# A change to a kernel

A Trainium2 kernel in raw Bass. Each change is traced through the code before it is run; then its result is given, and at the end why.

## The inputs

From the reference program:

~~~python
kernel_name = 'mk_audio_tower_d1_tok_aud1d1024_r4_7cfa3a'
~~~

The reference program's inputs, by name, type and shape:

~~~text
x: float32 [64, 2048]
L0_tok_W_h: float32 [32, 1024]
L0_tok_b_h: float32 [1024]
L0_tok_W_o: float32 [1024, 256]
L0_tok_b_o: float32 [256]
L0_tok_W_r: float32 [32, 256]
L0_tok_b_r: float32 [256]
L0_ffn_wqkv: float32 [2, 256, 1536]
L0_ffn_q_scale: float32 [2, 64]
L0_ffn_k_scale: float32 [2, 64]
L0_ffn_wo: float32 [2, 512, 256]
L0_ffn_ln_g: float32 [2, 256]
L0_ffn_ln_b: float32 [2, 256]
L0_ffn_w1: float32 [2, 256, 1364]
L0_ffn_b1: float32 [2, 1364]
L0_ffn_w2: float32 [2, 682, 256]
L0_ffn_b2: float32 [2, 256]
~~~

## The kernel

This version passes the check below. Parts that the changes do not touch are left out, as marked.

~~~python
from contextlib import ExitStack
import numpy as np
import concourse.bass as bass
from concourse import mybir
F32 = mybir.dt.float32
F32R = mybir.dt.float32r
BF16 = mybir.dt.bfloat16
ALU = mybir.AluOpType
ACT = mybir.ActivationFunctionType
AX_X = mybir.AxisListType.X
P = 128
ROWS, LENGTH = 64, 2048
PATCH = 16
TOKENS = LENGTH // PATCH
D = 256
# ... lines 16 to 18 left out
IH, IHD = 16, 16
HEADS, HD = 8, 64
# ... lines 21 to 28 left out
GROUP = 4
GROUPS = ROWS // GROUP
# ... lines 31 to 33 left out
MASKED = -1e30
def need(eng, sem, n):
    if not isinstance(n, int) or n > 0:
        eng.wait_ge(sem, n)
# ... lines 38 to 42 left out
    def sb(self, name, shape, dt=F32):
        return self.ctx.enter_context(self.nc.sbuf_tensor(f"{self.stage}_{name}", shape, dt))
# ... lines 45 to 55 left out
        "ident": m.sb("ident", [P, P]),
        "ident_b": m.sb("ident_b", [P, P], BF16),
        "causal": m.sb("causal", [P, 4, P], BF16),
        "banks": m.psum("banks", [P, 8, 512]),
        "neg_half": m.sb("neg_half", [P, IH]),
    }
def split(dve, hi, lo, src, count, n):
    dve.tensor_copy(hi, src).then_inc(count, 1)
    dve.wait_ge(count, n + 1)
    dve.tensor_tensor(lo, src, hi.bitcast(F32), ALU.subtract).then_inc(count, 1)
def min_int(n, bound):
    return min(n, bound) if isinstance(n, int) else n
# ... lines 68 to 79 left out
def front(nc, c, weights, tables, x, W_h, b_h, W_o, b_o, W_r, b_r, h_out, n_out):
    NW = MID + D
    ROWS_W = 2 * PATCH + 2
    W = 2 * IHD
    OUT, STAT, CENT, SCORE, WEIGH, TURN, DONE, STORE = 8, 9, 10, 11, 12, 13, 14, 15
    with ExitStack() as ctx:
# ... lines 86 to 89 left out
        wo_hi = m.sb("wo_tok_hi", [P, KM, D], F32R)
        wo_lo = m.sb("wo_tok_lo", [P, KM, D], F32R)
# ... lines 92 to 94 left out
        h = m.sb("h", [P, 8, D])
        idle = m.sb("idle", [P, 1])
        n = Memory(nc, ctx, "ident")
# ... lines 98 to 100 left out
        eps = n.sb("eps", [P, 1])
        zero = n.sb("zero", [P, 1])
        var = n.sb("var", [P, 1])
# ... lines 104 to 113 stand in the diff
        att = n.sb("att", [P, 2, IH, IHD])
        h2 = n.sb("h2", [P, 4, D])
        stats2 = n.sb("stats2", [P, 6])
# ... lines 117 to 121 left out
        n2 = n.sb("n2", [P, 4, D])
        with ExitStack() as only_start:
# ... lines 124 to 127 left out
            wo = ms.sb("wo_tok", [P, KM, D])
            wo_half = ms.sb("wo_half", [P, KM, D])
# ... lines 130 to 133 left out
        ps_turn = banks[:, 4].rearrange("p (j n) -> p j n", n=P)
        ps_five = banks[:, 5]
        ps_out = ps_five.rearrange("p (h d) -> p h d", d=W)
        ps_hid = banks[:, 6]
        ps_h = banks[:, 7, 0:D]
# ... lines 139 to 144 left out
        cleared, made, pads, sel_made = [m.sem(k) for k in ("cleared", "made", "pads", "sel_made")]
# ... lines 146 to 153 left out
        with nc.Block() as block:
            @block.sync
            def _(sp):
# ... lines 157 to 164 left out
                for done, row, src in ((1, 0, w_in_hi[0:PATCH]), (1, 2 * PATCH, w_in_hi[:]), (2, PATCH, w_in_lo[0:PATCH]),
                                       (2, 2 * PATCH + ROWS_W, w_in_lo[PATCH:ROWS_W])):
                    sp.wait_ge(win_split, done)
                    sp.dma_start(w_stack[row:row + src.shape[0], :].bitcast(F32), src.bitcast(F32)).then_inc(stacked, 16)
# ... lines 169 to 187 left out
            def _(pool):
                pool.memset(c["ident"][:], 0.0).then_inc(cleared, 1)
                pool.memset(x_stack[:].bitcast(F32), 1.0).then_inc(ones_set, 1)
                pool.wait_ge(cleared, 1)
                pool.affine_select(out=c["ident"][:], in_=c["ident"][:], compare_op=ALU.not_equal, fill=1.0, base=0,
                                   pattern=[[-1, P]], channel_multiplier=1).then_inc(made, 1)
                pool.memset(v1[:], 1.0).then_inc(pads, 1)
                pool.memset(top[:], 0.0).then_inc(pads, 1)
                pool.memset(eps[:], EPS).then_inc(pads, 1)
                pool.memset(zero[:], 0.0).then_inc(pads, 1)
                for ap, value in ((centre[:], -1.0 / TOKENS), (sel[:], 0.0), (c["ident_b"][:], 0.0),
                                  (c["causal"][:], 0.0), (c["neg_half"][:], -0.5)):
                    pool.memset(ap, value).then_inc(cleared, 1)
                pool.wait_ge(cleared, 6)
                pool.affine_select(out=centre[:], in_=centre[:], compare_op=ALU.not_equal, fill=1.0 - 1.0 / TOKENS,
                                   base=0, pattern=[[-1, P]], channel_multiplier=1).then_inc(pads, 1)
                for k in range(4):
                    pool.affine_select(out=sel[:], in_=sel[:], compare_op=ALU.not_equal, fill=-1.0, base=-W * k,
                                       pattern=[[-1, 4], [0, P]], channel_multiplier=1).then_inc(sel_made, 1)
# ... lines 207 to 214 stand in the diff
                pool.wait_ge(pads, 5)
                def cast(t, i, u, half):
# ... lines 217 to 220 left out
                    pool.tensor_tensor(idle[:], zero[:], zero[:], ALU.add)
                    pool.tensor_copy(hid_hi[:, slot, k], hid[:, half]).then_inc(hi_done, 1)
                    need(pool, hi_done, b + 1)
                    pool.tensor_tensor(hid_lo[:, slot, k], hid[:, half], hid_hi[:, slot, k].bitcast(F32),
                                       ALU.subtract).then_inc(lo_done, 1)
                def body(t, i, u, on):
                    if on(5):
                        cast(t - 1, i + (u - 1) // 8, (u - 1) % 8, 1)
                    if on(DONE):
# ... lines 230 to 232 left out
                        pool.tensor_tensor(h2[:, slot], att[:, slot % 2].rearrange("p h d -> p (h d)"),
                                           h[:, (u - DONE) % 8], ALU.add).then_inc(s["h2_done"], 1)
                    if on(STAT):
# ... lines 236 to 238 left out
                        pool.tensor_tensor(var[:], mv[:, slot, 1:2], eps[:], ALU.add).then_inc(s["eps"], 1)
                        need(pool, s["eps"], b + 1)
                        need(pool, s["norm"], b - 3)
                        pool.tensor_tensor(rstd[:, slot:slot + 1], var[:], c["neg_half"][:, 0:1], ALU.pow
                                           ).then_inc(s["rstd"], 1)
                    if on(4):
                        cast(t, i, u, 0)
                    if on(DONE):
# ... lines 247 to 249 left out
                        pool.tensor_tensor(var2[:], mv2[:, slot, 1:2], eps[:], ALU.add).then_inc(s["eps2"], 1)
                        need(pool, s["eps2"], b + 1)
                        need(pool, s["n2_done"], b - 3)
                        pool.tensor_tensor(rstd2[:, slot:slot + 1], var2[:], c["neg_half"][:, 0:1], ALU.pow
                                           ).then_inc(s["rstd2"], 1)
# ... lines 255 to 267 left out
            def _(act):
                act.wait_ge(wo_in, 16)
                act.activation(wo_half[:], wo[:], ACT.Copy, scale=0.5).then_inc(wo_halved, 1)
# ... lines 271 to 275 left out
                def body(t, i, u, on):
                    if on(STAT):
# ... lines 278 to 280 left out
                        act.activation(h[:, (u - STAT) % 8], ps_h, ACT.Copy).then_inc(h_done, 1)
# ... lines 282 to 287 left out
                    if on(CENT):
# ... lines 289 to 291 left out
                        act.activation(cT[:, (u - CENT) % 2], ps_turn, ACT.Copy).then_inc(s["cT_ready"], 1)
                    if on(0) and u % 4 == 3:
# ... lines 294 to 296 left out
                        act.activation(xT[:, u // 4], ps_hid[0:STACK], ACT.Copy).then_inc(xT_ready, 1)
                    if on(SCORE):
# ... lines 299 to 301 left out
                        act.activation(topT[:], ps_turn[:, 0], ACT.Copy).then_inc(s["mT_ready"], 1)
                    if on(4):
                        tanh(t, 0)
                    if on(SCORE):
                        for g in range(2):
                            need(act, s["shifted"], b + 1)
                            need(act, s["outT_ps"], b - 1)
                            act.activation(E[:, (u - SCORE) % 2, 2 * g:2 * g + 2], ps_S[:, 2 * g:2 * g + 2], ACT.Exp
                                           ).then_inc(s["exp_done"], 1)
                    if on(4):
                        tanh(t, 1)
                    if on(WEIGH):
# ... lines 314 to 316 left out
                        act.activation(outT[:], ps_turn, ACT.Copy).then_inc(s["outT_ready"], 1)
                run_eights(act, ROWS, STORE, body)
            @block.vector
            def _(dve):
# ... lines 321 to 330 left out
                def body(t, i, u, on):
                    if isinstance(t, int) and t == 2:
                        dve.wait_ge(wo_halved, 1)
                        split(dve, wo_hi[:], wo_lo[:], wo_half[:], wo_split, 0)
                        dve.wait_ge(pads, 5)
# ... lines 336 to 366 left out
                    if on(0) and u % 4 == 1:
# ... lines 368 to 373 left out
                        dve.tensor_tensor(x_stack[:, slot, :, 2 * PATCH:3 * PATCH], x_tok[:, slot],
                                          x_stack[:, slot, :, 0:PATCH].bitcast(F32), ALU.subtract).then_inc(x_lo, 1)
                    if on(4):
                        silu(t, 0)
                    if on(STAT):
# ... lines 379 to 381 left out
                        dve.tensor_scalar(v1[:, slot, :, 0:IHD],
                                          h[:, (u - STAT) % 8].rearrange("p (h d) -> p h d", d=IHD), mv[:, slot, 0:1],
                                          rstd[:, slot:slot + 1], ALU.subtract, ALU.mult).then_inc(s["norm"], 1)
# ... lines 385 to 395 left out
            def _(pe):
                pe.wait_ge(made, 1)
# ... lines 398 to 426 left out
                def body(t, i, u, on):
                    if on(SCORE):
# ... lines 429 to 431 left out
                        for j in range(4):
                            for k in range(4):
                                own = slice(W * k, W * k + W)
# ... lines 435 to 437 left out
                    if on(CENT):
                        b, (_, slot) = t - CENT, turn_slot(i, u, CENT, 4)
                        if isinstance(t, int) and b == 0:
                            pe.wait_ge(pads, 5)
# ... lines 442 to 444 left out
                        for j in range(4):
                            last = pe.matmul(ps_turn[:, j], v1[:, slot, 4 * j:4 * j + 4].rearrange("p h d -> p (h d)"),
                                             centre[:], start=True, stop=True)
                        last.then_inc(s["cT_ps"], 1)
                    if on(0) and u % 4 == 3:
# ... lines 450 to 453 left out
                        for r in range(GROUP):
                            last = pe.transpose(ps_hid[0:STACK, r * P:(r + 1) * P], x_stack[:, u // 4, r].bitcast(F32),
                                                c["ident"][:])
# ... lines 457 to 461 left out
                    if on(SCORE):
                        b = t - SCORE
# ... lines 464 to 471 stand in the diff
                        b = t - SCORE
                        need(pe, s["mT_ready"], b + 1)
                        for j in range(4):
                            for k in range(4):
                                own = slice(W * k, W * k + W)
                                last = pe.matmul(ps_S[:, k, j * P:(j + 1) * P], sel[own, j], topT[own], start=False,
                                                 stop=(j == 3), skip_group_check=True)
# ... lines 479 to 483 left out
                    if on(WEIGH):
                        b, (_, slot) = t - WEIGH, turn_slot(i, u, WEIGH, 4)
                        need(pe, s["exp_done"], 2 * b + 2)
                        need(pe, s["mT_ready"], min_int(t - SCORE + 1, ROWS))
                        need(pe, s["cT_ready"], min_int(t - CENT + 1, ROWS))
                        need(pe, s["outT_ready"], b)
                        for j in range(4):
                            for k in range(4):
                                last = pe.matmul(ps_turn[W * k:W * k + W, j], v1[:, slot, 4 * j + k],
                                                 E[:, slot % 2, k, j * P:(j + 1) * P], start=True, stop=True,
                                                 skip_group_check=True)
# ... lines 495 to 522 left out
class Tables:
    def __init__(self, nc, m, q_scale, k_scale, cos, sin, ln_g, ln_b, b1):
# ... lines 525 to 534 left out
        self.cleared, self.loaded, self.made = m.sem("tab_clear"), m.sem("tab_ld"), m.sem("tabs")
# ... lines 536 to 540 left out
        for layer in range(DEPTH):
# ... lines 542 to 546 left out
        for layer in range(DEPTH):
# ... lines 548 to 558 left out
    def scale(self, dve):
        half = HD // 2
        dve.wait_ge(self.loaded, 16 * (2 * DEPTH + 2))
        for layer in range(DEPTH):
            scales = self.scales[:, layer]
            dve.tensor_tensor(self.cos_s[:, layer, :, 0], self.cos_t[:], scales, ALU.mult).then_inc(self.made, 1)
            for lo, hi in ((0, half), (half, 0)):
                dve.tensor_tensor(self.sin_s[:, layer, :, 0, lo:lo + half], self.sin_t[:, :, lo:lo + half],
                                  scales[:, :, hi:hi + half], ALU.mult).then_inc(self.made, 1)
class Weights:
# ... lines 569 to 625 left out
    def split_attention(self, pool, layer, piece):
# ... lines 627 to 632 left out
        split(pool, hi, lo, self.stage[:, 0:KI * D if piece == KD else 3 * INNER], self.a_split, n)
        self.done = (n + 2, self.done[1])
    def split_forward(self, pool, layer, piece, part):
# ... lines 636 to 641 left out
        src = self.stage[:, 0:NB * P if piece < KD else KH * D]
        if part == 0:
            pool.tensor_copy(hi, src).then_inc(self.f_split, 1)
        else:
            pool.wait_ge(self.f_split, n + 1)
            pool.tensor_tensor(lo, src, hi.bitcast(F32), ALU.subtract).then_inc(self.f_split, 1)
        self.done = (self.done[0], n + 2)
def layers(nc, c, w, tables, xa, xb, out, extra):
    half = HD // 2
    LAST = DEPTH - 1
    cos_s, sin_s, g_col, b_col, b1_col = tables.cos_s, tables.sin_s, tables.g_col, tables.b_col, tables.b1_col
    with ExitStack() as ctx:
        m = Memory(nc, ctx, "attn")
        x = m.sb("x_", [P, 2, D])
# ... lines 656 to 661 stand in the diff
        neg_top = m.sb("neg_top", [P, 2, HEADS // 2])
        nbias = m.sb("nbias", [P, 2, HEADS // 2])
        sums = m.sb("sums", [P, 2, HEADS // 2])
        rsum = m.sb("rsum", [P, 2, HEADS // 2])
        oT_hi = m.sb("oT_hi", [P, KI, P], F32R)
        oT_lo = m.sb("oT_lo", [P, KI, P], F32R)
        x_new = m.sb("x_new", [P, 2, D])
        banks = c["banks"]
        ps_qk = banks[:, 0:2]
# ... lines 671 to 673 left out
        ps_s = banks[:, 5:7]
        ps_x = banks[:, 7]
        x_ld, res_ld = [m.sem("x_ld0"), m.sem("x_ld1")], [m.sem("res_ld0"), m.sem("res_ld1")]
        stored = [m.sem("st0"), m.sem("st1")]
        pads = m.sem("pads")
        s = {n: m.sem(n) for n in (
            "xT_ps", "xT_hi", "xT_lo", "qk_ps", "v_ps", "squared", "normed", "rn_done", "rot_a", "rot_b", "roped",
            "qk_done", "v_done", "q_ps", "k_ps", "qT_done", "kT_done", "s_ps", "top_done", "nbias_done", "exp_done",
# ... lines 682 to 685 left out
        add = n.sb("add", [P, 2, GROUP, D])
# ... lines 687 to 693 left out
        yT_hi = n.sb("xT_hi", [P, 2, KD, GT], F32R)
        yT_lo = n.sb("xT_lo", [P, 2, KD, GT], F32R)
# ... lines 696 to 702 left out
        y_ld = [n.sem(f"x_ld{k}") for k in range(4)]
# ... lines 704 to 710 left out
        with ExitStack() as only_attention:
            ma = Memory(nc, only_attention, "attn")
            sq = ma.sb("sq", [P, 2 * HEADS, HD])
            rot_a = ma.sb("rot_a", [P, 2, HEADS, HD])
            rot_b = ma.sb("rot_b", [P, 2, HEADS, HD])
            qk = ma.sb("qk", [P, 2, 2, HEADS * HD])
# ... lines 717 to 719 left out
            E = ma.sb("E", [P, 2, HEADS // 2, P])
            ET = ma.sb("ET", [P, 2, HEADS // 2, P])
# ... lines 722 to 727 left out
        def shifted(ap, t):
            return ap[bass.ds(GROUP * t, GROUP), 0:P - 1, P:D].rearrange("b n f -> n b f")
# ... lines 730 to 735 left out
            sp.dma_start(y[:, u, :, P:3 * P], rows(xb, local)).then_inc(y_ld[u], 16)
        def load_row(sp, layer, t, i, u):
# ... lines 738 to 744 stand in the diff
                step = t - L if isinstance(t, int) else None
                if on(0) and not (layer and step in (0, 1)):
# ... lines 747 to 751 left out
                if on(5):
                    need(sp, s["x_done"], t - 6)
                    sp.dma_start(x_res[:, (u - 5) % 2], xa[t - 5 - L]).then_inc(res_ld[(u - 5) % 2], 16)
                if on(6):
                    need(sp, s["x_done"], t - 5)
                    sp.dma_start(xb[t - 6 - L], x_new[:, u % 2]).then_inc(stored[u % 2], 16)
            run_from(sp, L, ROWS, 6, body)
        def forward_sync(sp, layer):
            G = layer * GROUPS
            y_out = out if layer == LAST else xa
            def body(t, i, u, on):
                step = t - G if isinstance(t, int) else None
                if on(0) and step not in (0, 1):
                    load_group(sp, layer, t, i, u)
                if layer < LAST and step in (GROUPS, GROUPS + 1):
                    row = (layer + 1) * ROWS + step - GROUPS
                    load_row(sp, layer + 1, row, row // 4, row % 4)
                if on(2) and layer == LAST:
                    need(sp, f["sum_done"], GROUP * (t - 3))
                    sp.dma_start(add[:, u % 2], rows(extra, t - 2 - G)).then_inc(add_ld[u % 2], 16)
# ... lines 772 to 775 left out
        def group_rstd(pool, t):
            need(pool, f["eps_done"], t + 1)
            need(pool, f["norm"], GROUP * t)
            pool.tensor_tensor(rstd[:], var[:], c["neg_half"][:, 0:GROUP], ALU.pow).then_inc(f["rstd_done"], 1)
        def attention_pool(pool, layer):
            L = layer * ROWS
            def body(t, i, u, on):
                step = t - L if isinstance(t, int) else None
                if on(1):
                    b, slot = t - 1, (u - 1) % 2
                    need(pool, s["rot_a"], b + 1)
                    need(pool, s["rot_b"], b + 1)
                    need(pool, s["k_ps"], b - 1)
                    pool.tensor_tensor(qk[:, slot].rearrange("p a n -> p (a n)"),
                                       rot_a[:].rearrange("p a h d -> p (a h d)"),
# ... lines 791 to 802 stand in the diff
                    if step:
                        w.split_forward(pool, layer, (step - 1) // 2, (step - 1) % 2)
# ... lines 805 to 808 left out
            run_from(pool, L, ROWS, 5, body)
        def forward_pool(pool, layer):
            G = layer * GROUPS
            def body(t, i, u, on):
                step = t - G if isinstance(t, int) else None
# ... lines 814 to 823 left out
        def group_high(act, layer, t, u):
            for kk in range(KD):
                need(act, f["xT_ps"], KD * t + kk + 1)
                need(act, f["xT_lo"], KD * (t - 1) + kk + 1)
                act.activation(yg[:, kk], ps_T[:, kk], ACT.Identity, bias=b_col[:, layer, kk:kk + 1],
                               scale=g_col[:, layer, kk:kk + 1]).then_inc(f["xg"], 1)
            for kk in range(KD):
                need(act, f["xg"], KD * t + kk + 1)
                need(act, f["h_ps"], KH * (t - 1))
                act.activation(yT_hi[:, u % 2, kk], yg[:, kk], ACT.Copy).then_inc(f["xT_hi"], 1)
        def attention_scalar(act, layer):
            L = layer * ROWS
            def exps(t, u, r):
# ... lines 837 to 840 left out
                for i in range(HEADS // 2):
                    h = 2 * i + r
                    last = act.activation(E[:, r, i], ps_s[:, r, i * P:(i + 1) * P], ACT.Exp,
                                          bias=nbias[:, r, i:i + 1], scale=rn[:, slot, h:h + 1],
                                          accum_out=sums[:, r, i:i + 1])
                last.then_inc(s["exp_done"], 1)
            def body(t, i, u, on):
                step = t - L if isinstance(t, int) else None
                if step == ROWS + 3:
                    group_high(act, layer, layer * GROUPS, 0)
# ... lines 851 to 867 stand in the diff
                    need(act, s["v_ps"], b + 1)
                    need(act, s["o_ps"], b - 3)
                    act.activation(v[:, (u - 1) % 4], ps_v[:], ACT.Copy).then_inc(s["v_done"], 1)
                if on(2):
# ... lines 872 to 874 left out
                    act.activation(qT[:].rearrange("p k n -> p (k n)"), ps_q[:], ACT.Copy).then_inc(s["qT_done"], 1)
                    need(act, s["k_ps"], b + 1)
                    act.activation(kT[:].rearrange("p k n -> p (k n)"), ps_k[:], ACT.Copy).then_inc(s["kT_done"], 1)
                if on(4):
                    b = t - 4
# ... lines 880 to 885 stand in the diff
                    for r, src in ((0, ps_q), (1, ps_k)):
                        need(act, s["e_ps"], 2 * b + r + 1)
                        act.activation(ET[:, r].rearrange("p i n -> p (i n)"), src[:], ACT.Copy
                                       ).then_inc(s["et_done"], 1)
            run_from(act, L, ROWS, 5, body)
        def forward_scalar(act, layer):
            G = layer * GROUPS
            act.wait_ge(h_pads, 2)
            def body(t, i, u, on):
                step = t - G if isinstance(t, int) else None
                for p, k in enumerate(ORDER):
                    if on(1):
# ... lines 898 to 905 left out
                        else:
                            g_rows = slice(G_AT, G_AT + HTAIL)
# ... lines 908 to 911 left out
                        if k < FULL:
                            act.activation(h_hi[:, slot, k], gated[:, p % 2], ACT.Copy).then_inc(f["h_hi"], 1)
# ... lines 914 to 919 left out
        def group_statistics(dve, t, i, u):
# ... lines 921 to 923 left out
            for r in range(GROUP):
                dve.bn_stats(stats[:, r], y[:, u, r, 0:D]).then_inc(f["stat"], 1)
# ... lines 926 to 930 left out
            dve.tensor_scalar(var[:], mv[:, :, 1], EPS, None, ALU.add).then_inc(f["eps_done"], 1)
        def group_normalise(dve, t, u):
            need(dve, f["rstd_done"], t + 1)
            need(dve, f["xT_ps"], KD * t)
            for r in range(GROUP):
                dve.tensor_scalar(yn[:, r], y[:, u, r, 0:D], mv[:, r, 0:1], rstd[:, r:r + 1],
                                  ALU.subtract, ALU.mult).then_inc(f["norm"], 1)
        def group_low(dve, t, u):
            for kk in range(KD):
                need(dve, f["xT_hi"], KD * t + kk + 1)
                dve.tensor_tensor(yT_lo[:, u % 2, kk], yg[:, kk], yT_hi[:, u % 2, kk].bitcast(F32),
                                  ALU.subtract).then_inc(f["xT_lo"], 1)
        def attention_vector(dve, layer):
            L = layer * ROWS
            ps_qkh = ps_qk.rearrange("p a (h d) -> p a h d", d=HD)
            def normalise(t, r):
                b = t - 3
                need(dve, s["exp_done"], 2 * b + r + 1)
                need(dve, s["en_done"], 2 * b + r - 1)
                dve.reciprocal(rsum[:, r], sums[:, r]).then_inc(s["rsum_done"], 1)
                need(dve, s["rsum_done"], 2 * b + r + 1)
                dve.tensor_tensor(E[:, r], E[:, r], rsum[:, r].unsqueeze(2).to_broadcast([P, HEADS // 2, P]),
                                  ALU.mult).then_inc(s["en_done"], 1)
# ... lines 954 to 969 stand in the diff
                    for lo_, hi_ in ((0, half), (half, 0)):
                        last = dve.tensor_tensor(rot_b[:, :, :, lo_:lo_ + half], ps_qkh[:, :, :, hi_:hi_ + half],
                                                 sin_s[:, layer, :, :, lo_:lo_ + half].to_broadcast(
# ... lines 973 to 978 stand in the diff
                if on(5):
                    b, hf, slot = t - 5, 2 * i + (u - 5) // 2, (u - 5) % 2
                    need(dve, s["out_ps"], b + 1)
# ... lines 982 to 993 stand in the diff
                    need(dve, s["nbias_done"], b)
# ... lines 995 to 1001 stand in the diff
                if step == ROWS + 2:
                    group_normalise(dve, layer * GROUPS, 0)
                if on(4):
                    b = t - 4
                    need(dve, s["oT_hi"], b + 1)
# ... lines 1007 to 1012 stand in the diff
        def forward_vector(dve, layer):
            G = layer * GROUPS
            dve.wait_ge(h_pads, 2)
            def block_of(t, u, p):
# ... lines 1017 to 1020 left out
                dve.scalar_tensor_tensor(out=gated[0:r, p % 2], in0=ps_h[p % 2][0][0:r],
                                         scalar=b1_col[0:r, layer, at:at + 1], in1=gate[0:r, p % 2],
                                         op0=ALU.add, op1=ALU.mult).then_inc(f["gated_done"], 1)
            def low_part(t, u, p):
                k, slot, j = ORDER[p], (u - 1) % 2, KH * (t - 1) + p
                need(dve, f["h_hi"], j + 1)
                if k < FULL:
                    dve.tensor_tensor(h_lo[:, slot, k], gated[:, p % 2], h_hi[:, slot, k].bitcast(F32),
                                      ALU.subtract).then_inc(f["h_lo"], 1)
                else:
                    dve.tensor_tensor(h_tail[G_AT:G_AT + HTAIL, slot], gated[0:HTAIL, p % 2],
                                      h_tail[0:HTAIL, slot].bitcast(F32), ALU.subtract).then_inc(f["h_lo"], 1)
            def row_done(t, i, u, r):
# ... lines 1034 to 1038 left out
                if layer < LAST:
                    dve.tensor_tensor(dst, ps_out[r % 2], y[:, (u - 2) % 4, r, P:3 * P], ALU.add).then_inc(f["sum_done"], 1)
                else:
                    if r == 0:
                        need(dve, add_ld[u % 2], 16 * (2 * (i - G // 4) + (u - 2) // 2 + 1))
                    dve.tensor_tensor(dst, ps_out[r % 2], y[:, (u - 2) % 4, r, P:3 * P], ALU.add).then_inc(f["x_done"], 1)
                    need(dve, f["x_done"], j + 1 - LAST * ROWS)
                    dve.tensor_tensor(dst, dst, add[:, u % 2, r], ALU.add).then_inc(f["sum_done"], 1)
# ... lines 1047 to 1065 left out
        def group_turn(pe, t):
            need(pe, f["norm"], GROUP * (t + 1))
            need(pe, f["xg"], KD * t)
            for kk in range(KD):
                for r in range(GROUP):
                    last = pe.transpose(ps_T[:, kk, r * P:(r + 1) * P], yn[:, r, (1 - kk) * P:(2 - kk) * P],
                                        c["ident"][:])
                last.then_inc(f["xT_ps"], 1)
        def hidden(pe, layer, t, u, p):
            k, slot, j = ORDER[p], (u - 1) % 2, KH * (t - 1) + p
            need(pe, f["gated_done"], j - 1)
            if p == 0:
                need(pe, f["xT_hi"], KD * t)
                need(pe, f["xT_lo"], KD * t)
            if p == 1 and isinstance(t, int) and t == layer * GROUPS + 1:
# ... lines 1081 to 1089 left out
        def attention_tensor(pe, layer):
            L = layer * ROWS
            def project(out_, slot, cols):
                for k in range(KD):
                    pe.matmul(out_, xT_hi[:, slot, k], w.w_hi[:, k, cols], start=(k == 0), stop=False)
                    pe.matmul(out_, xT_hi[:, slot, k], w.w_lo[:, k, cols], start=False, stop=False)
                    last = pe.matmul(out_, xT_lo[:, slot, k], w.w_hi[:, k, cols], start=False, stop=(k == KD - 1))
                return last
# ... lines 1098 to 1105 stand in the diff
                    last.then_inc(s["xT_ps"], 1)
                if on(1):
# ... lines 1108 to 1117 stand in the diff
                    need(pe, s["v_done"], b)
                    need(pe, s["oT_lo"], b - 3)
                    project(ps_v[:], slot, slice(2 * INNER, 3 * INNER)).then_inc(s["v_ps"], 1)
                if step == ROWS + 4:
                    pe.wait_ge(w.f_split, 2 * w.PIECES * (layer + 1))
                    hidden(pe, layer, layer * GROUPS + 1, 1, 0)
                if on(5):
# ... lines 1125 to 1131 stand in the diff
                        pe.matmul(out_, oT_hi[:, k], w.wo_hi[:, k], start=(k == 0), stop=False)
                        pe.matmul(out_, oT_hi[:, k], w.wo_lo[:, k], start=False, stop=False)
                        last = pe.matmul(out_, oT_lo[:, k], w.wo_hi[:, k], start=False, stop=(k == KI - 1))
                    last.then_inc(s["out_ps"], 1)
                if on(2):
# ... lines 1137 to 1141 left out
                    for a, dst, done in ((0, ps_q, "q_ps"), (1, ps_k, "k_ps")):
                        for k in range(KI):
# ... lines 1144 to 1149 stand in the diff
                    need(pe, s["v_done"], min_int(t, L + ROWS))
                    need(pe, s["oT_lo"], b)
                    for j in range(HEADS // 2):
                        for r in range(2):
                            h = 2 * j + r
                            last = pe.matmul(ps_v[r * HD:(r + 1) * HD, j * P:(j + 1) * P],
                                             v[:, u, h * HD:(h + 1) * HD], ET[:, r, j], start=True, stop=True)
# ... lines 1157 to 1168 stand in the diff
                            last = pe.matmul(ps_s[:, r, j * P:(j + 1) * P], qT[part, j], kT[part, j], start=False,
                                             stop=True, skip_group_check=True)
                    last.then_inc(s["s_ps"], 1)
                if on(3):
                    b = t - 3
                    need(pe, s["et_done"], 2 * b)
                    for r, dst in ((0, ps_q), (1, ps_k)):
                        need(pe, s["en_done"], 2 * b + r + 1)
                        for j in range(HEADS // 2):
                            last = pe.transpose(dst[:, j * P:(j + 1) * P], E[:, r, j], c["ident"][:])
                        last.then_inc(s["e_ps"], 1)
                if step == ROWS + 2:
                    need(pe, s["exp_done"], 2 * (L + ROWS))
                    group_turn(pe, layer * GROUPS)
            run_from(pe, L, ROWS, 5, body)
        def forward_tensor(pe, layer):
            G = layer * GROUPS
            def row_out(t, u, r):
# ... lines 1187 to 1191 left out
                tok = slice(r * P, (r + 1) * P)
# ... lines 1193 to 1198 left out
            def body(t, i, u, on):
                step = t - G if isinstance(t, int) else None
# ... lines 1201 to 1208 left out
        with nc.Block() as block:
            @block.sync
            def _(sp):
                for layer in range(DEPTH):
                    attention_sync(sp, layer)
                    forward_sync(sp, layer)
# ... lines 1215 to 1222 stand in the diff
                pool.memset(h_tail[96:P].bitcast(F32), 1.0).then_inc(h_pads, 1)
                pool.wait_ge(h_pads, 2)
                for layer in range(DEPTH):
                    attention_pool(pool, layer)
# ... lines 1227 to 1233 stand in the diff
                    forward_scalar(act, layer)
            @block.vector
            def _(dve):
                dve.wait_ge(tables.made, 3 * DEPTH)
                dve.wait_ge(pads, 2)
                dve.wait_ge(tables.columns, 16 * 6 * DEPTH)
                for layer in range(DEPTH):
                    attention_vector(dve, layer)
# ... lines 1242 to 1247 stand in the diff
        m.end()
        n.end()
# ... lines 1250 to 1255 left out
def layer_forward(nc, c, layer, ln_g, ln_b, w1, b1, w2, b2, x_in, y_out, extra):
    if layer < DEPTH - 1:
        return
    wqkv, q_scale, k_scale, wo, cos, sin, xa, xb = c["attention"]
    with ExitStack() as ctx:
# ... lines 1261 to 1264 left out
        layers(nc, c, weights, tables, xa, xb, y_out, extra)
# ... lines 1266 to 1269 left out
def rotary_tables():
    half_idx = np.arange(0, HD, 2, dtype=np.float32)
    inv_freq = (np.float32(1.0) / np.float32(10000.0) ** (half_idx / np.float32(HD))).astype(np.float32)
# ... lines 1273 to 1275 left out
    base = (half_idx + np.float32(0.4 * HD)) / np.float32(1.4 * HD)
# ... lines 1277 to 1284 left out
def audio_tower(nc, x, W_h, b_h, W_o, b_o, W_r, b_r, wqkv, q_scale, k_scale, wo, ln_g, ln_b, w1, b1, w2, b2,
                cos, sin, out):
    shape = (ROWS, TOKENS, D)
    h1, h2, xa, xb = [nc.dram_tensor(n, shape, F32, kind="Internal").ap() for n in ("h1", "h2", "xa", "xb")]
# ... lines 1289 to 1292 left out
        for layer in range(DEPTH):
# ... lines 1294 to 1310 left out
~~~

## The check

Each version is built for the chip and then run in the instruction-level simulator with its race detector on. The run must end, and the outputs must be finite and agree with the reference within bounds. A version can fail by a data race, a semaphore race, a deadlock, NaN or inf, wrong values, a read of memory that it has not written, or a refusal by the build. The simulator fills memory that was never written with NaN and refuses most reads of bytes that still belong to an earlier tile. The race detector takes semaphore waits and drains, with what follows from them, as order. Queue order serves between TensorE's matmuls and transposes, except in the row-tile case below; on another engine it does not order a compute instruction's write after an earlier compute instruction's read, whatever the distance. It also counts as data races, when nothing orders them, two engines on one PSUM bank and 32-partition quadrant, reads included; two matmuls from different row tiles of one tiling mode into one bank and quadrant; and two Pool instructions in which different Q7 cores both read or both write the same 16 partitions, the cores being counted from each operand's start partition. A wait on an engine's compute instruction covers its earlier compute instructions. Most reads of SBUF or PSUM bytes last written under another tensor's name are refused, padding included.

## Change 1, to the kernel above

~~~diff
--- before.py
+++ after.py
@@ -104,10 +104,10 @@
         rstd = n.sb("rstd", [P, 4])
         v1 = n.sb("v1", [P, 4, IH, W])
         centre = n.sb("centre", [P, P])
-        sel = n.sb("sel", [P, 4, P])
+        sel = n.sb("sel", [P, 4, P], BF16)
         cT = n.sb("cT", [P, 2, 4, P])
-        top = n.sb("top", [P, 4, W])
-        topT = n.sb("topT", [P, P])
+        top = n.sb("top", [P, 4, W], BF16)
+        topT = n.sb("topT", [P, P], BF16)
         E = n.sb("E", [P, 2, 4, 512])
         outT = n.sb("outT", [P, 4, P])
         rsum = n.sb("rsum", [P, IH])
@@ -207,8 +207,12 @@
                     pool.wait_ge(sel_made, k + 1)
                 pool.affine_select(out=c["ident_b"][:], in_=c["ident_b"][:], compare_op=ALU.not_equal, fill=1.0,
                                    base=0, pattern=[[-1, P]], channel_multiplier=1).then_inc(made, 1)
-                pool.affine_select(out=c["causal"][:], in_=c["causal"][:], compare_op=ALU.is_ge, fill=MASKED, base=0,
-                                   pattern=[[0, 4], [-1, P]], channel_multiplier=1).then_inc(made, 1)
+                for r in range(2):
+                    own = c["causal"][r * HD:(r + 1) * HD]
+                    pool.wait_ge(made, r + 2)
+                    pool.affine_select(out=own, in_=own, compare_op=ALU.is_ge, fill=MASKED, base=0,
+                                       pattern=[[0, 4], [-1, P]], channel_multiplier=1).then_inc(made, 1)
+                pool.wait_ge(made, 4)
                 tables.clear(pool)
                 pool.wait_ge(stacked, 64)
                 pool.wait_ge(wo_split, 2)
@@ -464,8 +468,10 @@
                         need(pe, s["max_done"], 2 * b + 2)
                         need(pe, s["cT_ready"], min_int(t - CENT + 1, ROWS))
                         need(pe, s["outT_ready"], b - 1)
-                        pe.transpose(ps_turn[:, 0], top[:].rearrange("p k w -> p (k w)"), c["ident"][:]
-                                     ).then_inc(s["mT_ps"], 1)
+                        if isinstance(t, int) and b == 0:
+                            pe.wait_ge(made, 2)
+                        pe.matmul(ps_turn[:, 0], top[:].rearrange("p k w -> p (k w)"), c["ident_b"][:], start=True,
+                                  stop=True).then_inc(s["mT_ps"], 1)
                     if on(OUT):
                         row_out(t, i, u, 4, 6)
                     if on(SCORE):
@@ -656,6 +662,7 @@
         x_res = m.sb("x_res", [P, 2, D])
         xT_hi = m.sb("xT_hi", [P, 2, KD, P], F32R)
         xT_lo = m.sb("xT_lo", [P, 2, KD, P], F32R)
+        tiny = m.sb("tiny", [P, 2 * HEADS])
         ss = m.sb("ss", [P, 2 * HEADS])
         ssm = m.sb("ssm", [P, 2 * HEADS])
         rn = m.sb("rn", [P, 2, 2 * HEADS])
@@ -738,7 +745,9 @@
             need(sp, s["xT_ps"], t - 1)
             if layer:
                 need(sp, y_stored, 16 * (i + 1 - ROWS // 4))
-            sp.dma_start(x[:, u % 2], xa[t - layer * ROWS]).then_inc(x_ld[u % 2], 16)
+            row = xa[t - layer * ROWS]
+            sp.dma_start(x[:, u % 2, 0:P], row[:, 0:P]).then_inc(x_ld[u % 2], 16)
+            sp.dma_start(x[1:P, u % 2, P:D], row[0:P - 1, P:D]).then_inc(x_ld[u % 2], 16)
         def attention_sync(sp, layer):
             L = layer * ROWS
             def body(t, i, u, on):
@@ -791,12 +800,15 @@
                                        rot_b[:].rearrange("p a h d -> p (a h d)"), ALU.add).then_inc(s["roped"], 1)
                     need(pool, s["normed"], 2 * b + 2)
                     need(pool, s["exp_done"], 2 * (b - 1))
-                    pool.tensor_tensor(rn[:, slot], ssm[:], c["neg_half"][:], ALU.pow).then_inc(s["rn_done"], 1)
-                    need(pool, s["rn_done"], b + 1)
+                    pool.tensor_tensor(rn[:, slot, HEADS:], ssm[:, HEADS:], c["neg_half"][:, HEADS:], ALU.pow
+                                       ).then_inc(s["rn_done"], 1)
+                    need(pool, s["rn_done"], 2 * b + 1)
                     need(pool, s["roped"], b + 1)
                     kh = qk[:, slot, 1].rearrange("p (h d) -> p h d", d=HD)
                     pool.tensor_tensor(kh, kh, rn[:, slot, HEADS:].unsqueeze(2).to_broadcast([P, HEADS, HD]),
                                        ALU.mult).then_inc(s["qk_done"], 1)
+                    pool.tensor_tensor(rn[:, slot, 0:HEADS], ssm[:, 0:HEADS], c["neg_half"][:, 0:HEADS], ALU.pow
+                                       ).then_inc(s["rn_done"], 1)
                 if step is not None and step <= 2 * w.PIECES:
                     if step == 1:
                         need(pool, f["out_ps"], layer * ROWS)
@@ -851,17 +863,10 @@
                 if on(0):
                     need(act, s["xT_ps"], t + 1)
                     need(act, s["v_ps"], t - 1)
-                    act.activation(xT_hi[:, u % 2, 0], ps_x[:, 0:P], ACT.Copy).then_inc(s["xT_hi"], 1)
-                    act.activation(xT_hi[:, u % 2, 1, 1:P], ps_x[:, P:2 * P - 1], ACT.Copy).then_inc(s["xT_hi"], 1)
+                    act.activation(xT_hi[:, u % 2].rearrange("p k n -> p (k n)"), ps_x[:, 0:D], ACT.Copy
+                                   ).then_inc(s["xT_hi"], 1)
                 if on(3):
                     exps(t, u, 0)
-                if on(1):
-                    b = t - 1
-                    need(act, s["qk_ps"], b + 1)
-                    need(act, s["normed"], 2 * b - 1)
-                    act.activation(sq[:].rearrange("p h d -> p (h d)"), ps_qk[:].rearrange("p a n -> p (a n)"),
-                                   ACT.Square).then_inc(s["squared"], 1)
-                if on(3):
                     exps(t, u, 1)
                 if on(1):
                     b = t - 1
@@ -880,6 +885,12 @@
                     need(act, s["o_ps"], b + 1)
                     need(act, s["out_ps"], b)
                     act.activation(oT_hi[:].rearrange("p k n -> p (k n)"), ps_v[:], ACT.Copy).then_inc(s["oT_hi"], 1)
+                if on(1):
+                    b = t - 1
+                    need(act, s["rot_b"], b + 1)
+                    need(act, s["normed"], 2 * b - 1)
+                    act.activation(sq[:].rearrange("p h d -> p (h d)"), ps_qk[:].rearrange("p a n -> p (a n)"),
+                                   ACT.Square).then_inc(s["squared"], 1)
                 if on(3):
                     b = t - 3
                     need(act, s["o_ps"], b)
@@ -954,16 +965,13 @@
             def body(t, i, u, on):
                 step = t - L if isinstance(t, int) else None
                 if on(0):
-                    need(dve, s["xT_hi"], 2 * t + 2)
-                    dve.tensor_tensor(xT_lo[:, u % 2, 0], ps_x[:, 0:P], xT_hi[:, u % 2, 0].bitcast(F32), ALU.subtract
+                    need(dve, s["xT_hi"], t + 1)
+                    dve.tensor_tensor(xT_lo[:, u % 2].rearrange("p k n -> p (k n)"), ps_x[:, 0:D],
+                                      xT_hi[:, u % 2].rearrange("p k n -> p (k n)").bitcast(F32), ALU.subtract
                                       ).then_inc(s["xT_lo"], 1)
-                    dve.tensor_tensor(xT_lo[:, u % 2, 1, 1:P], ps_x[:, P:2 * P - 1],
-                                      xT_hi[:, u % 2, 1, 1:P].bitcast(F32), ALU.subtract).then_inc(s["xT_lo"], 1)
-                if on(3):
-                    normalise(t, 0)
                 if on(1):
                     b = t - 1
-                    need(dve, s["squared"], b + 1)
+                    need(dve, s["qk_ps"], b + 1)
                     need(dve, s["roped"], b)
                     dve.tensor_tensor(rot_a[:], ps_qkh, cos_s[:, layer].to_broadcast([P, 2, HEADS, HD]), ALU.mult
                                       ).then_inc(s["rot_a"], 1)
@@ -973,6 +981,7 @@
                                                      [P, 2, HEADS, half]), ALU.mult)
                     last.then_inc(s["rot_b"], 1)
                 if on(3):
+                    normalise(t, 0)
                     normalise(t, 1)
                 if step == ROWS + 1:
                     group_statistics(dve, layer * GROUPS, layer * GROUPS // 4, 0)
@@ -982,12 +991,6 @@
                     need(dve, res_ld[slot], 16 * (hf + 1))
                     need(dve, stored[slot], 16 * hf)
                     dve.tensor_tensor(x_new[:, slot], ps_x[:, D:2 * D], x_res[:, slot], ALU.add).then_inc(s["x_done"], 1)
-                if on(1):
-                    b = t - 1
-                    need(dve, s["rn_done"], b)
-                    dve.tensor_reduce(ss[:], sq[:], AX_X, ALU.add).then_inc(s["normed"], 1)
-                    need(dve, s["normed"], 2 * b + 1)
-                    dve.tensor_scalar(ssm[:], ss[:], 1e-24, None, ALU.max).then_inc(s["normed"], 1)
                 if on(2):
                     b, slot = t - 2, u % 2
                     need(dve, s["s_ps"], b + 1)
@@ -995,7 +998,7 @@
                     dve.tensor_reduce(neg_top[:], ps_s[:].rearrange("p r (i n) -> p r i n", n=P), AX_X, ALU.max,
                                       negate=True).then_inc(s["top_done"], 1)
                     need(dve, s["top_done"], b + 1)
-                    need(dve, s["rn_done"], b + 1)
+                    need(dve, s["rn_done"], 2 * b + 2)
                     need(dve, s["exp_done"], 2 * b)
                     dve.tensor_tensor(nbias[:], neg_top[:], rn[:, slot, 0:HEADS].rearrange("p (i r) -> p r i", r=2),
                                       ALU.mult).then_inc(s["nbias_done"], 1)
@@ -1007,6 +1010,13 @@
                     dve.tensor_tensor(oT_lo[:].rearrange("p k n -> p (k n)"), ps_v[:],
                                       oT_hi[:].rearrange("p k n -> p (k n)").bitcast(F32), ALU.subtract
                                       ).then_inc(s["oT_lo"], 1)
+                if on(1):
+                    b = t - 1
+                    need(dve, s["squared"], b + 1)
+                    need(dve, s["rn_done"], 2 * b)
+                    dve.tensor_reduce(ss[:], sq[:], AX_X, ALU.add).then_inc(s["normed"], 1)
+                    need(dve, s["normed"], 2 * b + 1)
+                    dve.tensor_tensor(ssm[:], ss[:], tiny[:], ALU.max).then_inc(s["normed"], 1)
                 if step == ROWS + 3:
                     group_low(dve, layer * GROUPS, 0)
             run_from(dve, L, ROWS, 5, body)
@@ -1098,8 +1108,8 @@
             def body(t, i, u, on):
                 step = t - L if isinstance(t, int) else None
                 if on(0):
-                    need(pe, x_ld[u % 2], 16 * (2 * i + u // 2 + 1))
-                    need(pe, s["xT_lo"], 2 * t)
+                    need(pe, x_ld[u % 2], 32 * (2 * i + u // 2 + 1))
+                    need(pe, s["xT_lo"], t)
                     need(pe, s["x_done"], t - 5)
                     for k in range(KD):
                         last = pe.transpose(ps_x[:, k * P:(k + 1) * P], x[:, u % 2, k * P:(k + 1) * P], c["ident"][:])
@@ -1108,10 +1118,9 @@
                     b, slot = t - 1, (u - 1) % 2
                     if step == 1:
                         pe.wait_ge(w.a_split, 2 * w.PIECES * (layer + 1))
-                    need(pe, s["xT_hi"], 2 * b + 2)
-                    need(pe, s["xT_lo"], 2 * b + 2)
-                    need(pe, s["rot_a"], b)
-                    need(pe, s["rot_b"], b)
+                    need(pe, s["xT_hi"], b + 1)
+                    need(pe, s["xT_lo"], b + 1)
+                    need(pe, s["squared"], b)
                     for j in range(2):
                         last = project(ps_qk[:, j], slot, slice(j * INNER, (j + 1) * INNER))
                     last.then_inc(s["qk_ps"], 1)
@@ -1125,7 +1134,7 @@
                     b = t - 5
                     need(pe, s["oT_hi"], b + 1)
                     need(pe, s["oT_lo"], b + 1)
-                    need(pe, s["xT_lo"], 2 * min_int(t + 1, L + ROWS))
+                    need(pe, s["xT_lo"], min_int(t + 1, L + ROWS))
                     need(pe, s["x_done"], b)
                     out_ = ps_x[:, D:2 * D]
                     for k in range(KI):
@@ -1144,6 +1153,8 @@
                             last = pe.transpose(dst[:, k * P:(k + 1) * P], qk[:, slot, a, k * P:(k + 1) * P],
                                                 c["ident"][:])
                         last.then_inc(s[done], 1)
+                if on(2):
+                    need(pe, s["exp_done"], 2 * (t - 2))
                 if on(4):
                     b = t - 4
                     need(pe, s["et_done"], 2 * b + 2)
@@ -1157,12 +1168,15 @@
                     last.then_inc(s["o_ps"], 1)
                 if on(2):
                     b = t - 2
+                    for r in range(2):
+                        own = slice(r * HD, (r + 1) * HD)
+                        eye, rule = c["ident_b"][own, own], c["causal"][own]
+                        pe.matmul(ps_s[0:HD, r], eye, rule.rearrange("p i n -> p (i n)"),
+                                  start=True, stop=False, skip_group_check=True)
+                        pe.matmul(ps_s[HD:P, r].rearrange("p (i n) -> p i n", n=P)[:, :, HD:P], eye, rule[:, :, 0:HD],
+                                  start=True, stop=False, skip_group_check=True)
                     need(pe, s["qT_done"], b + 1)
                     need(pe, s["kT_done"], b + 1)
-                    need(pe, s["exp_done"], 2 * b)
-                    for r in range(2):
-                        pe.matmul(ps_s[:, r], c["ident_b"][:], c["causal"][:].rearrange("p i n -> p (i n)"),
-                                  start=True, stop=False, skip_group_check=True)
                     for j in range(HEADS // 2):
                         for r in range(2):
                             part = slice(r * HD, (r + 1) * HD)
@@ -1215,8 +1229,8 @@
                 sp.wait_ge(y_stored, 16 * GROUPS * DEPTH)
             @block.gpsimd
             def _(pool):
-                pool.memset(xT_hi[:, :, 1, 0:1].bitcast(F32), 0.0).then_inc(pads, 1)
-                pool.memset(xT_lo[:, :, 1, 0:1].bitcast(F32), 0.0).then_inc(pads, 1)
+                pool.memset(x[0:1, :, P:D], 0.0).then_inc(pads, 1)
+                pool.memset(tiny[:], 1e-24).then_inc(pads, 1)
                 pool.memset(y[0:1, :, :, 0:P], 0.0).then_inc(y_pad, 1)
                 pool.memset(h_tail[:].bitcast(F32), 0.0).then_inc(h_pads, 1)
                 pool.wait_ge(h_pads, 1)
@@ -1227,7 +1241,6 @@
                     forward_pool(pool, layer)
             @block.scalar
             def _(act):
-                act.wait_ge(pads, 2)
                 act.wait_ge(tables.columns, 16 * 6 * DEPTH)
                 for layer in range(DEPTH):
                     attention_scalar(act, layer)
@@ -1242,6 +1255,7 @@
                     forward_vector(dve, layer)
             @block.tensor
             def _(pe):
+                pe.wait_ge(pads, 1)
                 for layer in range(DEPTH):
                     attention_tensor(pe, layer)
                     forward_tensor(pe, layer)
~~~

### Trace

1. Hunks in order.
   - Front `sel`, `top`, `topT` become BF16.
   - `causal` is built in two 64-partition halves; `made` ends at 4, not 3.
   - The front's `top` transpose becomes a bf16 matmul against `ident_b`, with a `made` wait.
   - `tiny` [P,16] is added.
   - The `x` load becomes two DMAs on one semaphore, 32 per row.
   - The rsqrt `pow` is split by half, with `rn_done` at 2 per row.
   - `xT_hi` and `xT_lo` are written whole, 1 increment each.
   - `exps(t, u, 1)` moves up. `Square` moves after the `oT_hi` copy and waits on `rot_b`.
   - Vector `rot_a` waits on `qk_ps`. Both normalises come together. The `ss`/`ssm` pair moves to the end of the trip.
   - PE waits are renumbered. The mask becomes four K=64 matmuls in banks 5 and 6, before the `qT_done` wait.
   - `pads` now counts the memsets of `x` row 0 and of `tiny`. ACT drops its wait and PE gains `wait_ge(pads, 1)`.

2. bf16 front tensors. `matmul(ps_turn[:, 0], top, ident_b, start=True)` gives top.T @ I in fp32, and both operands are bf16. `topT` is rounded again without loss. `sel[own, j]` and `topT[own]` are both bf16, K=32, as before in shape. Could rounding harm values? `ps_S` has keys on partitions and queries on columns, so the shift is one value per query and head. `v1` is memset to 1.0 beyond `0:IHD`, so the row sum uses the same rounded shift, which cancels in the quotient. The left-out lines that write `top` are not shown; a maximum written as bf16 is not a sum.

3. Is `ident_b` ready? Pool increments `made` to 1 for `ident` and 2 for `ident_b`. PE waits for 2 at b == 0. Pool reaches that point through `sel_made` 4, with no dependence on PE SCORE work among the printed lines.

4. Pool halves. `causal[64:128]` is counted from start partition 64, so other Q7 cores handle it than in the full-height memset. `cleared` ≥ 6 covers that memset. The halves wait `made` ≥ 2 and ≥ 3, then `made` ≥ 4 precedes later Pool work. The Trainium skill's GPSIMD page asks for exactly such a completion wait between different cores.

5. Contents of the halves. With base 0 and local partition p, each half keeps 0 where p - col ≥ 0 and has -1e30 elsewhere. Output rows 0-63 take all 128 columns of the rule. Output rows 64-127 take `rule[:, :, 0:HD]` at columns 64-127, so row 64+p and column 64+c are masked when c > p. Columns 0-63 need no mask there. The values match the triangular rule.

6. Written bits. For rows 64-127, are columns 0-63 of each head safe for the score matmul with `start=False`? The Trainium skill's PSUM page says `first_mm` clears the whole 2 KiB bank over the quadrants written. The second mask matmul therefore clears quadrants 2 and 3 and sets only the strided columns. Scores overwrite at columns 0-63 and add at 64-127. It leaves quadrants 0 and 1 alone, so the first mask survives.

7. Row tiles. For r=0, the masks have operands at partitions 0-63 and the scores use `part` 0-63, both bank 5. For r=1, all start at 64 in bank 6. No bank receives two row tiles here. Shapes are [64,512] against [64,512], and [64,4,64] against [64,4,64].

8. Earlier mask issue. PE waits `exp_done` ≥ 2(t-2) before on(4). At t=2 this is 0; at t=10 it is 16, which covers rows 0-7. Row 7's `neg_top` read precedes its exps through `nbias_done`. At layer 1, t=66, PE has already waited for `xT_lo` and `xT_hi` 66 in on(1), so older forward work on Vector and ACT is covered before banks 5 and 6 are rewritten. Can the wait deadlock? ACT trip t issues exps for t-3 before it needs `q_ps` or `o_ps`; `nbias` for t-3 comes from Vector trip t-1.

9. `x` load. At t=0 the need is 32, at t=2 (i=0, u=2) it is 64, and at t=64 (i=16) it is 32·33. Each row issues 16+16. The load for t waits `xT_ps` ≥ t-1, so the previous row in that slot was fully waited for and transposed. Thus no partial count can meet the wait. `x[1:P]` receives `row[0:P-1, P:D]`, the same one-token shift as the old `1:P` columns. Partition 0, columns 128-255, is written by the memset under `x`; no DMA touches it. The first `pads` increment is that memset, and PE waits for 1. `x` sits in `m`, which lives to the end, so layer 1 keeps the zeros.

10. Whole `xT`. ACT waits `xT_ps` t+1 and `v_ps` t-1; Vector waits `xT_hi` t+1; PE on(1) waits b+1 for both. The next transposes wait `xT_lo` t, and the output projection waits `xT_lo` t+1. Bank 7 is therefore handed on in turn, and `x_done` t-5 closes its other half.

11. Banks 0 and 1. PE finishes `qk_ps` b+1, Vector reads for `rot_a`/`rot_b`, ACT `Square` waits `rot_b` b+1, and PE's next projection waits `squared` b. The removed `rot_a`/`rot_b` waits on PE follow from `squared`. Vector and ACT never read together. `sq` reuse needs `normed` ≥ 2b-1, which is the previous reduce.

12. Norm chain. For b=5, Vector waits `squared` 6 and `rn_done` 10, writes `ss`, waits `normed` 11, and writes `ssm` as `normed` 12. Pool waits 12, then raises `rn_done` to 11 and later 12. `rn_done` 10 proves both earlier `ssm` halves were read, and it implies `normed` 10, so the `ss` overwrite is ordered too. `nbias` waits 2b+2, hence both halves; the exps' `scale=rn` follows through `nbias_done`. The `rn` slot is free once `exp_done` reaches 2(b-1). `tiny` is covered by Vector's `pads` 2.

13. Cycle test of one middle trip t. PE on(0), ACT and Vector on(0), PE projection, Vector rotation. ACT exps lead to Vector normalise and PE on(3). PE q/k transposes use trip t-1's `qk_done`. ACT then copies q/k, PE does o and scores, Vector does `neg_top` then `oT_lo`, ACT squares after `oT_hi`, Vector reduces, and Pool finishes. `rn_done` at Vector on(2) refers to Pool trip t-1, and that needed `normed` only from Vector trip t-1. No arrow returns. At t=ROWS+1 the last on(2) runs with the same counts, and draining trips add no new wait.

14. Space and operands. `tiny` adds 64 bytes per partition, and the front shrinks. `ALU.max` on two fp32 SBUF tensors is plain. ACT lost its `pads` wait but touches neither `x` nor `tiny`.

15. Weighing. No printed line leads to a failure. The riskiest new access is the score matmul over the unmasked lower-left block of banks 5 and 6; `start=True` on the `ps_s[HD:P, r]` matmul closes it. The residual risk is the left-out writer of bf16 `top` and any unseen wait on a renumbered semaphore. The forecast is a pass.

Verdict before the run: it passes the check (chance of passing: 83 in 100).

### Result

The version passed the check. It also gave the right result on a Trainium2 chip.

## Why change 1 passed

A near version failed with a data race:

~~~text
RaceCondition: Serialization hazard (Pool instruction with Q7 core 4 reading SBUF partitions 64-79 then Pool instruction with Q7 core 0 reading SBUF partitions 64-79): the earlier instruction is Pool instruction #23 and engine Pool is only synchronized with Pool instructions through #22 when the current instruction issues; two Q7 cores both reading, or both writing, the same 16 SBUF partitions at the same time can corrupt data and hang the Pool engine (seen on trn2 hardware). Make the Pool engine wait for the earlier instruction's completion before it issues the current one.
Earlier instruction:
[cut]
~~~

From that version to this one:

~~~diff
--- before.py
+++ after.py
@@ -210,6 +210,8 @@
                 for r in range(2):
                     own = c["causal"][r * HD:(r + 1) * HD]
+                    pool.wait_ge(made, r + 2)
                     pool.affine_select(out=own, in_=own, compare_op=ALU.is_ge, fill=MASKED, base=0,
                                        pattern=[[0, 4], [-1, P]], channel_multiplier=1).then_inc(made, 1)
+                pool.wait_ge(made, 4)
                 tables.clear(pool)
                 pool.wait_ge(stacked, 64)
@@ -1152,4 +1154,6 @@
                                                 c["ident"][:])
                         last.then_inc(s[done], 1)
+                if on(2):
+                    need(pe, s["exp_done"], 2 * (t - 2))
                 if on(4):
                     b = t - 4
@@ -1165,5 +1169,4 @@
                 if on(2):
                     b = t - 2
-                    need(pe, s["exp_done"], 2 * b)
                     for r in range(2):
                         own = slice(r * HD, (r + 1) * HD)
~~~

The easiest place to break was the Pool preamble. The old `causal` select ran full height, so every Q7 core kept its own 16 partitions. The new r=1 half starts at partition 64, so its core 0 handles partitions 64-79, which core 4 handles in every full-height Pool instruction.

The near version lacked `pool.wait_ge(made, r + 2)` and `pool.wait_ge(made, 4)`. Its message names core 4 reading 64-79 in Pool instruction #23, then core 0 reading 64-79, with synchronization only through #22. The pair is likely the full-height `ident_b` select followed by the r=1 half; the r=0 half uses only partitions 0-63. The two touch different tensors, so the rule concerns the cores and partitions, not data. That rule comes from the check and the message.

Here `made` is 1 after `ident` and 2 after `ident_b`. The r=0 half waits for 2, the r=1 half for 3, and `made` ≥ 4 closes both halves before `tables.clear(pool)`. What the race detector says without that last wait alone is not run.

On PE, the new mask writes are ordered by `need(pe, s["exp_done"], 2 * (t - 2))`, which equals the old `2 * b`. The message says nothing about the move of that wait.

The trace in hindsight. The forecast was right. Step 4 decided it: it saw that the half starting at 64 changes the cores and quoted the `made` waits 2, 3 and 4. It did not name the `ident_b` select as the likely partner, and step 15 put the greatest risk in PSUM instead.

Step 4 is false in "asks for exactly such a completion wait": the GPSIMD page asks it for a read of partitions that a different core wrote in the preceding instruction. Two cores both reading the same 16 partitions is the rule of the check and the message.

Step 2 partly rests on left-out lines, the writer of `top`; that keys lie on the partitions of `ps_S` follows from the printed `E` copy and the WEIGH matmul. The pass and the chip result settle that doubt for these inputs, along with step 15's doubt about unseen waits on renumbered semaphores.

To carry over. When a full-height Pool instruction is split into one that starts at another partition, check for a completion wait between it and the Pool instructions before and after it that touch the same partitions through other cores, even where they use different tensors.
